# A change to a kernel

A Trainium2 kernel in raw Bass. Each change is traced through the code before it is run; then its result is given, and at the end why.

## The inputs

From the reference program:

~~~python
kernel_name = 'mk_flamingo_gated_d1_seqx_r8_68d43a'
~~~

The reference program's inputs, by name, type and shape:

~~~text
x: float32 [32, 128, 128]
ctx_1024: float32 [32, 128, 128]
g_xattn: float32 [1]
g_ffn: float32 [1]
L0_xattn_Wq: float32 [128, 128]
L0_xattn_bq: float32 [128]
L0_xattn_Wk: float32 [128, 128]
L0_xattn_bk: float32 [128]
L0_xattn_Wv: float32 [128, 128]
L0_xattn_bv: float32 [128]
L0_xattn_Wo: float32 [128, 128]
L0_xattn_bo: float32 [128]
L0_ffn_w_gate: int32 [384, 128]
L0_ffn_w_up: int32 [384, 128]
L0_ffn_w_down: int32 [128, 384]
~~~

## The kernel

This version passes the check below. Parts that the changes do not touch are left out, as marked.

~~~python
from contextlib import ExitStack
import concourse.bass as bass
from concourse import mybir
F32 = mybir.dt.float32
F32R = mybir.dt.float32r
BF16 = mybir.dt.bfloat16
I32 = mybir.dt.int32
ALU = mybir.AluOpType
ACT = mybir.ActivationFunctionType
AX = mybir.AxisListType.X
D = 128
S = 128
HD = 8
GRP = 4
HPG = 4
HEADS = GRP * HPG
ROWS = HPG * HD
NSLOT = 3
KROWS = NSLOT * ROWS
SEQ = 2
T = SEQ * S
HID_T = 3
PAIRS = HEADS // 2
VW = HD + 1
EPS = 1e-5
W_SCALE = 1.0 / 127.0
LEAD = 5
SCORE_SCALE = float(HD) ** -0.5
DMA = 16
HI = 0
LO = {"q": 2, "k": 1}
COPY = {"q": 1, "k": 2}
class Step:
    def __init__(self, i, p, blocks):
        self.i, self.p, self.blocks = i, p, blocks
        self.n = 2 * i + p
    def block(self, k):
        return 2 * self.i + (self.p + k)
    def par(self, k):
        return (self.p + k) % 2
    def half(self, k):
        return self.i + (self.p + k) // 2
    def has(self, k):
        return not isinstance(self.n, int) or 0 <= self.n + k < self.blocks
def build(nc, x, ctx_in, g_xattn, g_ffn, Wq, bq, Wk, bk, Wv, bv, Wo, bo, w_gate, w_up, w_down, out):
    NB = x.shape[0] // SEQ
    x_v = x.rearrange("(n b) t c -> n t b c", b=SEQ)
    c_v = ctx_in.rearrange("(n b) t c -> n t b c", b=SEQ)
    out_v = out.rearrange("(n b) t c -> n t b c", b=SEQ)
    with ExitStack() as stack:
        def sb(name, shape, dt=F32):
            return stack.enter_context(nc.sbuf_tensor(name, shape, dt))
        totals = {}
        def sem(name, total):
            s = stack.enter_context(nc.semaphore(name))
            totals[s] = total
            return s
        def wait(eng, s, count):
            if isinstance(count, int):
                count = min(count, totals[s])
                if count <= 0:
                    return
            eng.wait_ge(s, count)
        w_nat = sb("w_nat", [D, 4, D])
# ... lines 65 to 67 left out
        dn_nat = sb("dn_nat", [D, HID_T, D])
        wqT, wkT, wvT, woT = (sb(n, [D, D]) for n in ("wqT", "wkT", "wvT", "woT"))
        guT = sb("guT", [D, 2, HID_T, D])
        dnT = sb("dnT", [D, HID_T, D])
        ident = sb("ident", [D, D])
        ident_bf = sb("ident_bf", [D, D], BF16)
        head_sel = sb("head_sel", [D, HEADS, D], BF16)
        b_row = sb("b_row", [1, 2, D])
        b_row_p = sb("b_row_p", [1, 2, D])
        b_col = sb("b_col", [D, 2])
        b_grp = sb("b_grp", [ROWS, 2, GRP])
        one = sb("one", [1, 1])
        bv_col = sb("bv_col", [D, 1])
        bv_wide = sb("bv_wide", [D, D])
        bo_all = sb("bo_all", [D, D])
        gates = sb("gates", [D, 2])
        tanh_x = sb("tanh_x", [D, 1])
# ... lines 85 to 90 left out
        x_res = sb("x_res", [S, 2, SEQ, D])
# ... lines 92 to 97 left out
        k_new = sb("k_new", [KROWS, GRP, T], F32R)
        plain = {w: sb(f"{w}_plain", [KROWS, 2, GRP, T], F32R) for w in "qk"}
        wide = {w: sb(f"{w}_wide", [KROWS, 2, GRP, HPG, T], F32R) for w in "qk"}
# ... lines 101 to 103 left out
        neg_max_T = sb("neg_max_T", [D, SEQ, S], BF16)
        probs = sb("probs", [S, 2, HPG * S])
        o_raw = sb("o_raw", [D, 2, 2, S])
        o_inv = sb("o_inv", [S, 2, 2, GRP])
        o_tok = sb("o_tok", [S, D])
        oT = sb("oT", [D, S])
        x1 = sb("x1", [S, 2, SEQ, D])
        xn2 = sb("xn2", [S, SEQ, D])
# ... lines 112 to 117 left out
        def bank(name):
            return stack.enter_context(nc.psum_tensor(name, [128, 512], F32))
        ps_a = bank("ps_a")
        ps_b = bank("ps_b")
        ps_o = bank("ps_o")
        ps_t = bank("ps_t")
        ps_s = bank("ps_s")
        ps_k = bank("ps_k")
        ps_q = bank("ps_q")
        ps_m = bank("ps_m")
        ffn_bank = [ps_m, ps_k, ps_m]
        ps_s_bf = ps_s[:, :].bitcast(BF16)
        BT = NB * SEQ
        w_attn_in = sem("w_attn_in", 4 * DMA)
        w_ffn_in = sem("w_ffn_in", 3 * DMA)
        small_in = sem("small_in", 6 * DMA)
        x_loaded = [sem(f"x_loaded{i}", NB // 2 * DMA) for i in range(2)]
        c_loaded = [sem(f"c_loaded{i}", NB // 2 * DMA) for i in range(2)]
        res_loaded = [sem(f"res_loaded{i}", NB // 2 * DMA) for i in range(2)]
        WD = HPG * DMA
        k_copied = sem("k_copied", NB * DMA)
        plain_landed = {w: [sem(f"{w}_plain_landed{i}", NB // 2 * DMA) for i in range(2)] for w in "qk"}
        wide_landed = {w: [sem(f"{w}_wide_landed{i}", NB // 2 * WD) for i in range(2)] for w in "qk"}
        stored = [sem(f"stored{i}", NB // 2 * DMA) for i in range(2)]
        ident_set = sem("ident_set", 3)
        cleared = {"k": sem("k_cleared", 2), "q": sem("q_cleared", 2)}
        rows_set = sem("rows_set", 3)
        consts_set = sem("consts_set", 6)
        ffn_w_f32 = sem("ffn_w_f32", 2)
        tanh_ready = sem("tanh_ready", 2)
        attn_w_turned = sem("attn_w_turned", 1)
        attn_w_ready = sem("attn_w_ready", 6)
# ... lines 150 to 155 left out
        b_done = sem("b_done", BT * GRP)
# ... lines 157 to 167 left out
        xn2_turned = sem("xn2_turned", NB)
        max_T_ready = sem("max_T_ready", BT)
# ... lines 170 to 174 left out
        hi_ready = {w: sem(f"{w}_hi_ready", NB * GRP) for w in "qk"}
# ... lines 176 to 181 left out
        lo_ready = {w: sem(f"{w}_lo_ready", NB * GRP) for w in "qk"}
# ... lines 183 to 186 left out
        o_inv_done = sem("o_inv_done", 2 * BT)
        o_tok_ready = sem("o_tok_ready", 2 * BT)
        x1_ready = sem("x1_ready", BT)
# ... lines 190 to 193 left out
        xn2_ready = sem("xn2_ready", NB)
        res_ready = sem("res_ready", NB)
        h_ready = sem("h_ready", NB * HID_T)
        def run(eng, step, first, last, loop_first, loop_last):
            for n in range(first, loop_first):
                step(Step(n // 2, n % 2, NB))
            with eng.Fori(loop_first // 2, (loop_last + 1) // 2) as i:
                for p in range(2):
                    step(Step(i, p, NB))
            for n in range(loop_last + 1, last + 1):
                step(Step(n // 2, n % 2, NB))
        FIRST, LAST = -3, NB + 2
        LOOP_FIRST, LOOP_LAST = 6, NB - 5
        block = stack.enter_context(nc.Block())
        @block.sync
        def _(sp):
            def load_inputs(st, k):
                n, p = st.block(k), st.par(k)
                wait(sp, xn_ready, n - 1)
                sp.dma_start(x_in[:, p], x_v[n]).then_inc(x_loaded[p], DMA)
                wait(sp, xc_turned, n - 1)
                sp.dma_start(c_in[:, p], c_v[n]).then_inc(c_loaded[p], DMA)
            def load_residual(st):
                if st.has(1):
                    wait(sp, x1_ready, SEQ * st.n)
                    sp.dma_start(x_res[:, st.par(1)], x_v[st.block(1)]).then_inc(res_loaded[st.par(1)], DMA)
            def step(st):
                n, p = st.n, st.p
                if st.has(-3):
                    wait(sp, x2_ready, n - 2)
                    sp.dma_start(out_v[st.block(-3)], x2[:, st.par(-3)]).then_inc(stored[st.par(-3)], DMA)
                def widen(w, src):
                    if isinstance(n, int) and n < 0:
                        wait(sp, cleared[w], n + 3)
                    for j in range(HPG):
                        sp.dma_start(wide[w][j:KROWS:HPG, p, :, j, :].bitcast(F32),
                                     src[j:KROWS:HPG].bitcast(F32)).then_inc(wide_landed[w][p], DMA)
                def copy_slot(w, tile, landed):
                    sp.dma_start(tile[ROWS * COPY[w]:ROWS * (COPY[w] + 1)].bitcast(F32),
                                 tile[0:ROWS].bitcast(F32)).then_inc(landed, DMA)
                if st.has(2):
                    wait(sp, lo_ready["k"], GRP * (n + 3))
                    copy_slot("k", k_new, k_copied)
                    wait(sp, k_copied, DMA * (n + 3))
                    widen("k", k_new[:, :, :])
                if st.has(4):
                    load_inputs(st, 4)
                load_residual(st)
                if st.has(2):
                    wait(sp, b_done, 8 * (n + 1))
                    sp.dma_start(plain["k"][:, p].bitcast(F32), k_new[:, :, :].bitcast(F32)
                                 ).then_inc(plain_landed["k"][p], DMA)
                    wait(sp, lo_ready["q"], GRP * (n + 3))
                    copy_slot("q", plain["q"][:, p], plain_landed["q"][p])
                    wait(sp, plain_landed["q"][p], DMA * (st.half(2) + 1))
                    widen("q", plain["q"][:, p])
            load_inputs(Step(0, 0, NB), 0)
            sp.dma_start(w_nat[:, 0, :], Wq).then_inc(w_attn_in, DMA)
            sp.dma_start(w_nat[:, 1, :], Wk).then_inc(w_attn_in, DMA)
            sp.dma_start(w_nat[:, 2, :], Wv).then_inc(w_attn_in, DMA)
            sp.dma_start(w_nat[:, 3, :], Wo).then_inc(w_attn_in, DMA)
            sp.dma_start(b_row[:, 0, :], bq.unsqueeze(0)).then_inc(small_in, DMA)
            sp.dma_start(b_row[:, 1, :], bk.unsqueeze(0)).then_inc(small_in, DMA)
            sp.dma_start(bv_col[:, :], bv.unsqueeze(1)).then_inc(small_in, DMA)
            sp.dma_start(bo_all[:, :], bo.partition_broadcast(D)).then_inc(small_in, DMA)
            sp.dma_start(gates[:, 0:1], g_xattn.partition_broadcast(D)).then_inc(small_in, DMA)
            sp.dma_start(gates[:, 1:2], g_ffn.partition_broadcast(D)).then_inc(small_in, DMA)
            sp.dma_start(gu_int[:, 0], w_gate.rearrange("(t p) d -> p t d", p=D)).then_inc(w_ffn_in, DMA)
            sp.dma_start(gu_int[:, 1], w_up.rearrange("(t p) d -> p t d", p=D)).then_inc(w_ffn_in, DMA)
            sp.dma_start(dn_int[:, :, :], w_down.rearrange("p (t d) -> p t d", t=HID_T)).then_inc(w_ffn_in, DMA)
            run(sp, step, FIRST, LAST, LOOP_FIRST, LOOP_LAST)
            for p in range(2):
                sp.wait_ge(stored[p], NB // 2 * DMA)
        @block.gpsimd
        def _(pool):
            def normalise(which, src, dst, ready, n):
                wait(pool, var_ready[which], n + 1)
                pool.tensor_tensor(rstd[:, which, :], var_eps[:, which, :], neg_half[:, :],
                                   ALU.pow).then_inc(rstd_done[which], 1)
                wait(pool, rstd_done[which], n + 1)
                pool.tensor_tensor(dst[:, :, :], src,
                                   mean_var[:, which, :, 0].unsqueeze(2).to_broadcast([S, SEQ, D]),
                                   ALU.subtract).then_inc(centred[which], 1)
                wait(pool, centred[which], n + 1)
                pool.tensor_tensor(dst[:, :, :], dst[:, :, :],
                                   rstd[:, which, :].unsqueeze(2).to_broadcast([S, SEQ, D]),
                                   ALU.mult).then_inc(ready, 1)
            def step(st):
                n = st.n
                if st.has(3):
                    wait(pool, xc_turned, n + 3)
                    normalise(0, x_in[:, st.par(3)], xn, xn_ready, st.block(3))
                if st.has(0):
                    wait(pool, res_loaded[st.par(0)], DMA * (st.half(0) + 1))
                    pool.tensor_tensor(x_res[:, st.p], x_res[:, st.p],
                                       out_bias[:, :].unsqueeze(1).to_broadcast([S, SEQ, D]),
                                       ALU.add).then_inc(res_ready, 1)
                if st.has(-2):
                    for c in range(HID_T):
                        at = HID_T * (n - 2) + c
                        wait(pool, gated_done, at + 1)
                        wait(pool, down_done, n - 2)
                        pool.tensor_tensor(hT[:, c, :], gated[:, c, :], up[:, c, :], ALU.mult).then_inc(h_ready, 1)
                if st.has(-1):
                    wait(pool, xn2_turned, n - 1)
                    normalise(1, x1[:, st.par(-1)], xn2, xn2_ready, st.block(-1))
            pool.memset(ident[:, :], 0.0).then_inc(ident_set, 1)
            pool.wait_ge(ident_set, 1)
            pool.affine_select(out=ident[:, :], in_=ident[:, :], compare_op=ALU.not_equal, fill=1.0, base=0,
                               pattern=[[-1, D]], channel_multiplier=1).then_inc(ident_set, 1)
            pool.memset(neg_half[:, :], -0.5).then_inc(ident_set, 1)
            pool.wait_ge(ident_set, 3)
            pool.memset(wide["q"][:, 0].bitcast(F32), 0.0).then_inc(cleared["q"], 1)
            step(Step(-2, 1, NB))
            step(Step(-1, 0, NB))
            pool.memset(wide["q"][:, 1].bitcast(F32), 0.0).then_inc(cleared["q"], 1)
            step(Step(-1, 1, NB))
            pool.wait_ge(bias_ready, 1)
            run(pool, step, 0, LAST, LOOP_FIRST, LOOP_LAST)
        @block.vector
        def _(dve):
            def moments(which, src, m, used):
                wait(dve, used, m)
                for b in range(SEQ):
                    dve.bn_stats(stats[:, which, b, :], src[:, b, :]).then_inc(stats_done[which], 1)
                wait(dve, stats_done[which], SEQ * (m + 1))
                dve.memset(wait_word[:, :], 0.0)
                for b in range(SEQ):
                    dve.bn_aggr(mean_var[:, which, b, :], stats[:, which, b, :]).then_inc(mean_var_done[which], 1)
                wait(dve, mean_var_done[which], SEQ * (m + 1))
                dve.tensor_scalar(var_eps[:, which, :], mean_var[:, which, :, 1], EPS, None,
                                  ALU.add).then_inc(var_ready[which], 1)
            def step(st):
                n, p = st.n, st.p
                for u in range(8):
# ... lines 329 to 344 left out
                    if u == 1 and st.has(-3):
                        wait(dve, down_done, n - 2)
                        wait(dve, stored[st.par(-3)], DMA * st.half(-3))
                        dve.tensor_tensor(x2[:, st.par(-3)], ps_m[:, 0:T].rearrange("p (s d) -> p s d", s=SEQ),
                                          x1[:, st.par(-3)], ALU.add).then_inc(x2_ready, 1)
                    if g == 1 and st.has(-1):
                        wait(dve, proj_done, seq - 1)
                        wait(dve, res_ready, n)
                        wait(dve, x2_ready, n - 2)
                        dve.tensor_tensor(x1[:, st.par(-1), b, :], ps_s[:, 0:D], x_res[:, st.par(-1), b, :],
                                          ALU.add).then_inc(x1_ready, 1)
                    if g == 2 and st.has(b - 1):
# ... lines 357 to 361 left out
                        for i in range(2):
                            dve.reciprocal(o_inv[:, i], o_v[:, :, i, :, VW * i + HD]).then_inc(o_inv_done, 1)
                        wait(dve, o_inv_done, 2 * t + 2)
                        wait(dve, otok_turned, t)
                        for i in range(2):
                            dve.tensor_tensor(tok_v[:, :, :, i, :], o_v[:, :, i, :, VW * i:VW * i + HD],
                                              o_inv[:, i].unsqueeze(3).to_broadcast([S, 2, GRP, HD]),
                                              ALU.mult).then_inc(o_tok_ready, 1)
                    if split:
                        wait(dve, max_done, GRP * (nxt + 1))
                        wait(dve, max_turned, nxt)
                        dve.tensor_copy(neg_max_bf[:, 0, :], neg_max[:, ahead % 2, :]).then_inc(max_hi, 1)
                    if u in (4, 5, 6) and st.has(-2):
# ... lines 375 to 377 left out
                        dve.scalar_tensor_tensor(out=gated[:, u - 4, :], in0=th[:, u - 4, :], scalar=1.0,
                                                 in1=ffn_bank[u - 4][:, 0:T], op0=ALU.add,
                                                 op1=ALU.mult).then_inc(gated_done, 1)
                    if u == 5 and st.has(-1):
                        wait(dve, x1_ready, SEQ * n)
                        moments(1, x1[:, st.par(-1)], n - 1, xn2_ready)
                    for w, c, src, tile, at in (("k", 1, ps_k, k_new, (2, 2, 3, 3)),
                                                ("q", 0, ps_q, plain["q"][:, p], (4, 4, 7, 7))):
# ... lines 386 to 398 left out
            dve.memset(ps_o[:, :], 0.0).then_inc(consts_set, 1)
            dve.memset(v_ones[:, :, :, :, :], 1.0).then_inc(consts_set, 1)
            dve.memset(neg_max_T[:, :, :], 0.0).then_inc(consts_set, 1)
            dve.wait_ge(ident_set, 2)
            dve.tensor_copy(ident_bf[:, :], ident[:, :]).then_inc(consts_set, 1)
            dve.wait_ge(consts_set, 5)
            dve.tensor_tensor(head_sel[:, :, :], ident_bf[:, 0:HEADS].unsqueeze(2).to_broadcast([D, HEADS, D]),
                              ident_bf[:, HEADS:2 * HEADS].unsqueeze(2).to_broadcast([D, HEADS, D]),
                              ALU.add).then_inc(consts_set, 1)
            dve.wait_ge(small_in, 6 * DMA)
            for w in range(2):
                dve.tensor_copy(b_row_p[:, w, :].rearrange("p (g d j) -> p g j d", g=GRP, d=HD),
                                b_row[:, w, :].rearrange("p (g j d) -> p g j d", g=GRP, d=HD)
                                ).then_inc(rows_set, 1)
            dve.tensor_copy(bv_wide[:, :], bv_col[:, 0:1].to_broadcast([D, D])).then_inc(rows_set, 1)
            dve.memset(wide["k"][:, 0].bitcast(F32), 0.0).then_inc(cleared["k"], 1)
            dve.wait_ge(attn_w_turned, 1)
            dve.wait_ge(tanh_ready, 2)
            for w, wT in enumerate((wqT, wkT)):
                dve.tensor_copy(wT[:, :].rearrange("p (g d j) -> p g j d", g=GRP, d=HD),
                                ps_k[:, D * w:D * (w + 1)].rearrange("p (g j d) -> p g j d", g=GRP, d=HD)
                                ).then_inc(attn_w_ready, 1)
            dve.tensor_copy(wvT[:, :], ps_k[:, 2 * D:3 * D]).then_inc(attn_w_ready, 1)
            dve.tensor_scalar(woT[:, :], ps_k[:, 3 * D:4 * D], tanh_x[:, :], None, ALU.mult).then_inc(attn_w_ready, 1)
            dve.tensor_copy(b_col[:, :], ps_m[:, 0:2]).then_inc(attn_w_ready, 1)
            dve.tensor_copy(b_grp[:, :, :], ps_m[0:ROWS, 2:2 + 2 * GRP].rearrange("p (w g) -> p w g", w=2)
                            ).then_inc(attn_w_ready, 1)
            dve.wait_ge(bias_summed, 1)
            dve.scalar_tensor_tensor(out=out_bias[:, :], in0=bo_all[:, :], scalar=tanh_x[:, :], in1=ps_a[:, 0:D],
                                     op0=ALU.mult, op1=ALU.add).then_inc(bias_ready, 1)
            step(Step(-2, 1, NB))
            step(Step(-1, 0, NB))
            dve.wait_ge(ffn_w_turned, 1)
            dve.tensor_scalar(dnT[:, :, :], ps_t[:, 0:HID_T * D].rearrange("p (t d) -> p t d", t=HID_T),
                              tanh_f[:, :], 0.5, ALU.mult, ALU.mult).then_inc(dn_w_ready, 1)
            dve.memset(wide["k"][:, 1].bitcast(F32), 0.0).then_inc(cleared["k"], 1)
            run(dve, step, -1, LAST, LOOP_FIRST, LOOP_LAST)
        @block.scalar
        def _(act):
            def step(st):
                n, p = st.n, st.p
                for u in range(8):
# ... lines 441 to 465 left out
                    if g == 3 and st.has((b + 1) // SEQ):
                        wait(act, max_turned, seq + 2)
                        wait(act, b_done, GRP * seq)
                        act.copy(neg_max_T[0:2 * HEADS, 1 - b, :], ps_s_bf[0:2 * HEADS, 0:S]).then_inc(max_T_ready, 1)
# ... lines 470 to 491 left out
                    if u in (2, 3) and st.has(2):
                        wait(act, q_done, n + 3)
                        wait(act, a_done, 8 * (n + 1))
                        for gg in (0, 1) if u == 2 else (2, 3):
                            rows = slice(ROWS * gg, ROWS * (gg + 1))
                            act.activation(plain["q"][0:ROWS, p, gg, :], ps_q[rows, 0:T], ACT.Identity,
                                           bias=b_col[rows, 0:1]).then_inc(hi_ready["q"], 1)
            act.wait_ge(small_in, 6 * DMA)
            act.activation(tanh_x[:, :], gates[:, 0:1], ACT.Tanh).then_inc(tanh_ready, 1)
            act.activation(tanh_f[:, :], gates[:, 1:2], ACT.Tanh).then_inc(tanh_ready, 1)
            act.wait_ge(w_ffn_in, 3 * DMA)
            act.activation(gu_nat[:, :, :, :], gu_int[:, :, :, :], ACT.Copy, scale=W_SCALE).then_inc(ffn_w_f32, 1)
            act.activation(dn_nat[:, :, :], dn_int[:, :, :], ACT.Copy, scale=W_SCALE).then_inc(ffn_w_f32, 1)
            act.wait_ge(consts_set, 6)
            act.wait_ge(attn_w_ready, 6)
            step(Step(-2, 1, NB))
            step(Step(-1, 0, NB))
# ... lines 509 to 514 left out
        def _(pe):
            def values(n, b, g, par):
                seq = SEQ * n + b
                wait(pe, exp_done, GRP * seq + g + 1)
                if g == 0:
                    wait(pe, o_raw_ready, seq)
                    wait(pe, v_ready, n + 1)
                for jj in range(2):
                    pair = 2 * g + jj
                    r, c = pair // GRP, pair % GRP
                    mm = pe.matmul(ps_o[32 * c:32 * c + 2 * VW, r * 2 * S:(r + 1) * 2 * S],
                                   v_ones[:, par, b, 2 * pair:2 * pair + 2, :],
                                   probs[:, g % 2, jj * 2 * S:(jj + 1) * 2 * S], start=True, stop=True)
                mm.then_inc(av_done, 1)
# ... lines 529 to 541 left out
            def step(st):
                n, p = st.n, st.p
                for u in range(8):
# ... lines 545 to 550 left out
                    if st.has(0):
# ... lines 552 to 554 left out
                        wait(pe, exp_done, slot)
                        pe.matmul(ps_b[:, :], plain["k"][:, p, g, b * S:(b + 1) * S],
                                  wide["q"][:, p, g, :, b * S:(b + 1) * S],
                                  start=True, stop=False, skip_group_check=True)
                        wait(pe, max_T_ready, seq + 1)
                        for j in range(HPG):
                            mm = pe.matmul(ps_b[:, S * j:S * (j + 1)], head_sel[:, HPG * g + j, :],
                                           neg_max_T[:, b, :], start=False, stop=(j == HPG - 1),
                                           skip_group_check=True)
                        mm.then_inc(b_done, 1)
# ... lines 565 to 576 left out
                    if g == 1 and st.has(b - 1):
# ... lines 578 to 581 left out
                        for r in range(2):
                            for i in range(2):
                                mm = pe.transpose(ps_t[:, (2 * r + i) * S:(2 * r + i + 1) * S], o_raw[:, r, i, :],
                                                  ident[:, :])
                        mm.then_inc(o_turned, 1)
                    if g == 3 and st.has((b + 1) // SEQ):
                        wait(pe, max_split, seq + 2)
                        wait(pe, x1_ready, t)
                        wait(pe, max_T_ready, seq + 1)
                        pe.transpose(ps_s_bf[0:2 * HEADS, 0:S],
                                     neg_max_bf[:, :, :].rearrange("p w h -> p (w h)"),
# ... lines 593 to 596 left out
                    if u == 4 and st.has(1):
                        wait(pe, xcT_ready, n + 2)
                        wait(pe, oT_ready, SEQ * n)
                        for s in range(SEQ):
                            mm = pe.matmul(ps_t[:, D * s:D * (s + 1)], xcT[:, st.par(1), 1, S * s:S * (s + 1)],
                                           wvT[:, :], start=True, stop=True)
                        mm.then_inc(v_done, 1)
                    if g == 0 and st.has(-1):
                        wait(pe, oT_ready, seq - 1)
                        wait(pe, x1_ready, seq - 2)
                        wait(pe, max_T_ready, seq + 1)
                        pe.matmul(ps_s[:, 0:D], oT[:, :], woT[:, :], start=True, stop=True).then_inc(proj_done, 1)
                    if u == 0 and st.has(-3):
                        wait(pe, h_ready, HID_T * (n - 2))
# ... lines 611 to 651 left out
            pe.wait_ge(w_attn_in, 4 * DMA)
            for w in range(4):
                pe.transpose(ps_k[:, D * w:D * (w + 1)], w_nat[:, w, :], ident[:, :])
            pe.wait_ge(rows_set, 3)
            pe.wait_ge(consts_set, 6)
# ... lines 657 to 662 left out
            mm.then_inc(attn_w_turned, 1)
            pe.wait_ge(attn_w_ready, 6)
            pe.matmul(ps_a[:, 0:D], bv_wide[:, :], woT[:, :], start=True, stop=True).then_inc(bias_summed, 1)
            step(Step(-2, 1, NB))
            step(Step(-1, 0, NB))
            pe.wait_ge(ffn_w_f32, 2)
            for t in range(HID_T):
                for w in range(2):
                    pe.transpose((ps_b, ps_m)[w][:, D * t:D * (t + 1)], gu_nat[:, w, t, :], ident[:, :])
                mm = pe.transpose(ps_t[:, D * t:D * (t + 1)], dn_nat[:, t, :], ident[:, :])
            mm.then_inc(ffn_w_turned, 1)
            pe.wait_ge(bias_ready, 1)
            pe.wait_ge(dn_w_ready, 1)
# ... lines 676 to 678 left out
INPUTS = ["x", "ctx_1024", "g_xattn", "g_ffn", "L0_xattn_Wq", "L0_xattn_bq", "L0_xattn_Wk", "L0_xattn_bk",
          "L0_xattn_Wv", "L0_xattn_bv", "L0_xattn_Wo", "L0_xattn_bo", "L0_ffn_w_gate", "L0_ffn_w_up",
          "L0_ffn_w_down"]
def kernel(**inputs):
# ... lines 683 to 687 left out
    for name in INPUTS:
        a = np.ascontiguousarray(inputs[name])
        arrays[f"in_{name}"] = a
        args.append(nc.dram_tensor(f"in_{name}", a.shape, mybir.dt.from_np(a.dtype), kind="ExternalInput").ap())
    shape = arrays["in_x"].shape
    out = nc.dram_tensor("out_x", shape, F32, kind="ExternalOutput").ap()
# ... lines 694 to 697 left out
~~~

## The check

Each version is built for the chip and then run in the instruction-level simulator with its race detector on. The run must end, and the outputs must be finite and agree with the reference within bounds. A version can fail by a data race, a semaphore race, a deadlock, NaN or inf, wrong values, a read of memory that it has not written, or a refusal by the build. The simulator fills memory that was never written with NaN and refuses most reads of bytes that still belong to an earlier tile.

## Change 1, to the kernel above

~~~diff
--- before.py
+++ after.py
@@ -17,6 +17,7 @@
 ROWS = HPG * HD
 NSLOT = 3
 KROWS = NSLOT * ROWS
+MROWS = KROWS + 2
 SEQ = 2
 T = SEQ * S
 HID_T = 3
@@ -24,7 +25,7 @@
 VW = HD + 1
 EPS = 1e-5
 W_SCALE = 1.0 / 127.0
-LEAD = 5
+LEAD = 7
 SCORE_SCALE = float(HD) ** -0.5
 DMA = 16
 HI = 0
@@ -71,7 +72,6 @@
         dnT = sb("dnT", [D, HID_T, D])
         ident = sb("ident", [D, D])
         ident_bf = sb("ident_bf", [D, D], BF16)
-        head_sel = sb("head_sel", [D, HEADS, D], BF16)
         b_row = sb("b_row", [1, 2, D])
         b_row_p = sb("b_row_p", [1, 2, D])
         b_col = sb("b_col", [D, 2])
@@ -96,12 +96,12 @@
         xn = sb("xn", [S, SEQ, D])
         xcT = sb("xcT", [D, 2, 2, T])
         k_new = sb("k_new", [KROWS, GRP, T], F32R)
-        plain = {w: sb(f"{w}_plain", [KROWS, 2, GRP, T], F32R) for w in "qk"}
-        wide = {w: sb(f"{w}_wide", [KROWS, 2, GRP, HPG, T], F32R) for w in "qk"}
+        plain = {w: sb(f"{w}_plain", [r, 2, GRP, T], F32R) for w, r in (("q", KROWS), ("k", MROWS))}
+        wide = {w: sb(f"{w}_wide", [r, 2, GRP, HPG, T], F32R) for w, r in (("q", MROWS), ("k", KROWS))}
         v_ones = sb("v_ones", [S, 2, SEQ, HEADS, VW])
         neg_max = sb("neg_max", [S, 2, HEADS])
         neg_max_bf = sb("neg_max_bf", [S, 2, HEADS], BF16)
-        neg_max_T = sb("neg_max_T", [D, SEQ, S], BF16)
+        neg_max_T = sb("neg_max_T", [2 * HEADS, SEQ, S], F32R)
         probs = sb("probs", [S, 2, HPG * S])
         o_raw = sb("o_raw", [D, 2, 2, S])
         o_inv = sb("o_inv", [S, 2, 2, GRP])
@@ -128,9 +128,11 @@
         ffn_bank = [ps_m, ps_k, ps_m]
         ps_s_bf = ps_s[:, :].bitcast(BF16)
         BT = NB * SEQ
-        w_attn_in = sem("w_attn_in", 4 * DMA)
+        w_qk_in = sem("w_qk_in", 2 * DMA)
+        b_qk_in = sem("b_qk_in", 2 * DMA)
+        w_vo_in = sem("w_vo_in", 2 * DMA)
         w_ffn_in = sem("w_ffn_in", 3 * DMA)
-        small_in = sem("small_in", 6 * DMA)
+        small_in = sem("small_in", 4 * DMA)
         x_loaded = [sem(f"x_loaded{i}", NB // 2 * DMA) for i in range(2)]
         c_loaded = [sem(f"c_loaded{i}", NB // 2 * DMA) for i in range(2)]
         res_loaded = [sem(f"res_loaded{i}", NB // 2 * DMA) for i in range(2)]
@@ -138,15 +140,19 @@
         k_copied = sem("k_copied", NB * DMA)
         plain_landed = {w: [sem(f"{w}_plain_landed{i}", NB // 2 * DMA) for i in range(2)] for w in "qk"}
         wide_landed = {w: [sem(f"{w}_wide_landed{i}", NB // 2 * WD) for i in range(2)] for w in "qk"}
+        max_landed = [sem(f"max_landed{b}", NB * 2 * DMA) for b in range(SEQ)]
         stored = [sem(f"stored{i}", NB // 2 * DMA) for i in range(2)]
         ident_set = sem("ident_set", 3)
         cleared = {"k": sem("k_cleared", 2), "q": sem("q_cleared", 2)}
-        rows_set = sem("rows_set", 3)
-        consts_set = sem("consts_set", 6)
+        rows_set = sem("rows_set", 2)
+        bv_set = sem("bv_set", 1)
+        consts_set = sem("consts_set", 5)
         ffn_w_f32 = sem("ffn_w_f32", 2)
         tanh_ready = sem("tanh_ready", 2)
-        attn_w_turned = sem("attn_w_turned", 1)
-        attn_w_ready = sem("attn_w_ready", 6)
+        qk_w_turned = sem("qk_w_turned", 1)
+        qk_w_ready = sem("qk_w_ready", 4)
+        vo_w_turned = sem("vo_w_turned", 1)
+        vo_w_ready = sem("vo_w_ready", 2)
         bias_summed = sem("bias_summed", 1)
         bias_ready = sem("bias_ready", 1)
         ffn_w_turned = sem("ffn_w_turned", 1)
@@ -184,7 +190,7 @@
         mean_var_done = [sem("mean_var1_done", BT), sem("mean_var2_done", BT)]
         var_ready = [sem("var1_ready", NB), sem("var2_ready", NB)]
         gated_done = sem("gated_done", NB * HID_T)
-        o_inv_done = sem("o_inv_done", 2 * BT)
+        o_inv_done = sem("o_inv_done", BT)
         o_tok_ready = sem("o_tok_ready", 2 * BT)
         x1_ready = sem("x1_ready", BT)
         x2_ready = sem("x2_ready", NB)
@@ -202,7 +208,7 @@
                     step(Step(i, p, NB))
             for n in range(loop_last + 1, last + 1):
                 step(Step(n // 2, n % 2, NB))
-        FIRST, LAST = -3, NB + 2
+        LAST = NB + 2
         LOOP_FIRST, LOOP_LAST = 6, NB - 5
         block = stack.enter_context(nc.Block())
         @block.sync
@@ -213,15 +219,14 @@
                 sp.dma_start(x_in[:, p], x_v[n]).then_inc(x_loaded[p], DMA)
                 wait(sp, xc_turned, n - 1)
                 sp.dma_start(c_in[:, p], c_v[n]).then_inc(c_loaded[p], DMA)
-            def load_residual(st):
-                if st.has(1):
-                    wait(sp, x1_ready, SEQ * st.n)
-                    sp.dma_start(x_res[:, st.par(1)], x_v[st.block(1)]).then_inc(res_loaded[st.par(1)], DMA)
             def step(st):
                 n, p = st.n, st.p
                 if st.has(-3):
                     wait(sp, x2_ready, n - 2)
                     sp.dma_start(out_v[st.block(-3)], x2[:, st.par(-3)]).then_inc(stored[st.par(-3)], DMA)
+                if st.has(0):
+                    wait(sp, x1_ready, SEQ * (n - 1))
+                    sp.dma_start(x_res[:, p], x_v[st.block(0)]).then_inc(res_loaded[p], DMA)
                 def widen(w, src):
                     if isinstance(n, int) and n < 0:
                         wait(sp, cleared[w], n + 3)
@@ -236,32 +241,32 @@
                     copy_slot("k", k_new, k_copied)
                     wait(sp, k_copied, DMA * (n + 3))
                     widen("k", k_new[:, :, :])
+                    wait(sp, lo_ready["q"], GRP * (n + 3))
+                    copy_slot("q", plain["q"][:, p], plain_landed["q"][p])
                 if st.has(4):
                     load_inputs(st, 4)
-                load_residual(st)
                 if st.has(2):
                     wait(sp, b_done, 8 * (n + 1))
-                    sp.dma_start(plain["k"][:, p].bitcast(F32), k_new[:, :, :].bitcast(F32)
+                    sp.dma_start(plain["k"][0:KROWS, p].bitcast(F32), k_new[:, :, :].bitcast(F32)
                                  ).then_inc(plain_landed["k"][p], DMA)
-                    wait(sp, lo_ready["q"], GRP * (n + 3))
-                    copy_slot("q", plain["q"][:, p], plain_landed["q"][p])
                     wait(sp, plain_landed["q"][p], DMA * (st.half(2) + 1))
                     widen("q", plain["q"][:, p])
             load_inputs(Step(0, 0, NB), 0)
-            sp.dma_start(w_nat[:, 0, :], Wq).then_inc(w_attn_in, DMA)
-            sp.dma_start(w_nat[:, 1, :], Wk).then_inc(w_attn_in, DMA)
-            sp.dma_start(w_nat[:, 2, :], Wv).then_inc(w_attn_in, DMA)
-            sp.dma_start(w_nat[:, 3, :], Wo).then_inc(w_attn_in, DMA)
-            sp.dma_start(b_row[:, 0, :], bq.unsqueeze(0)).then_inc(small_in, DMA)
-            sp.dma_start(b_row[:, 1, :], bk.unsqueeze(0)).then_inc(small_in, DMA)
+            sp.dma_start(w_nat[:, 1, :], Wk).then_inc(w_qk_in, DMA)
+            sp.dma_start(b_row[:, 1, :], bk.unsqueeze(0)).then_inc(b_qk_in, DMA)
+            sp.dma_start(w_nat[:, 0, :], Wq).then_inc(w_qk_in, DMA)
+            sp.dma_start(b_row[:, 0, :], bq.unsqueeze(0)).then_inc(b_qk_in, DMA)
+            load_inputs(Step(0, 1, NB), 0)
+            sp.dma_start(w_nat[:, 2, :], Wv).then_inc(w_vo_in, DMA)
+            sp.dma_start(w_nat[:, 3, :], Wo).then_inc(w_vo_in, DMA)
+            sp.dma_start(gates[:, 0:1], g_xattn.partition_broadcast(D)).then_inc(small_in, DMA)
+            sp.dma_start(gates[:, 1:2], g_ffn.partition_broadcast(D)).then_inc(small_in, DMA)
             sp.dma_start(bv_col[:, :], bv.unsqueeze(1)).then_inc(small_in, DMA)
             sp.dma_start(bo_all[:, :], bo.partition_broadcast(D)).then_inc(small_in, DMA)
-            sp.dma_start(gates[:, 0:1], g_xattn.partition_broadcast(D)).then_inc(small_in, DMA)
-            sp.dma_start(gates[:, 1:2], g_ffn.partition_broadcast(D)).then_inc(small_in, DMA)
             sp.dma_start(gu_int[:, 0], w_gate.rearrange("(t p) d -> p t d", p=D)).then_inc(w_ffn_in, DMA)
             sp.dma_start(gu_int[:, 1], w_up.rearrange("(t p) d -> p t d", p=D)).then_inc(w_ffn_in, DMA)
             sp.dma_start(dn_int[:, :, :], w_down.rearrange("p (t d) -> p t d", t=HID_T)).then_inc(w_ffn_in, DMA)
-            run(sp, step, FIRST, LAST, LOOP_FIRST, LOOP_LAST)
+            run(sp, step, -2, LAST, LOOP_FIRST, LOOP_LAST)
             for p in range(2):
                 sp.wait_ge(stored[p], NB // 2 * DMA)
         @block.gpsimd
@@ -280,6 +285,9 @@
                                    ALU.mult).then_inc(ready, 1)
             def step(st):
                 n = st.n
+                if st.has(-2):
+                    wait(pool, xn2_turned, n - 2)
+                    normalise(1, x1[:, st.par(-2)], xn2, xn2_ready, st.block(-2))
                 if st.has(3):
                     wait(pool, xc_turned, n + 3)
                     normalise(0, x_in[:, st.par(3)], xn, xn_ready, st.block(3))
@@ -294,18 +302,17 @@
                         wait(pool, gated_done, at + 1)
                         wait(pool, down_done, n - 2)
                         pool.tensor_tensor(hT[:, c, :], gated[:, c, :], up[:, c, :], ALU.mult).then_inc(h_ready, 1)
-                if st.has(-1):
-                    wait(pool, xn2_turned, n - 1)
-                    normalise(1, x1[:, st.par(-1)], xn2, xn2_ready, st.block(-1))
             pool.memset(ident[:, :], 0.0).then_inc(ident_set, 1)
             pool.wait_ge(ident_set, 1)
             pool.affine_select(out=ident[:, :], in_=ident[:, :], compare_op=ALU.not_equal, fill=1.0, base=0,
                                pattern=[[-1, D]], channel_multiplier=1).then_inc(ident_set, 1)
             pool.memset(neg_half[:, :], -0.5).then_inc(ident_set, 1)
             pool.wait_ge(ident_set, 3)
-            pool.memset(wide["q"][:, 0].bitcast(F32), 0.0).then_inc(cleared["q"], 1)
+            pool.memset(wide["k"][:, 0].bitcast(F32), 0.0).then_inc(cleared["k"], 1)
             step(Step(-2, 1, NB))
             step(Step(-1, 0, NB))
+            pool.memset(wide["q"][:, 0].bitcast(F32), 0.0).then_inc(cleared["q"], 1)
+            pool.memset(wide["k"][:, 1].bitcast(F32), 0.0).then_inc(cleared["k"], 1)
             pool.memset(wide["q"][:, 1].bitcast(F32), 0.0).then_inc(cleared["q"], 1)
             step(Step(-1, 1, NB))
             pool.wait_ge(bias_ready, 1)
@@ -347,7 +354,7 @@
                         wait(dve, stored[st.par(-3)], DMA * st.half(-3))
                         dve.tensor_tensor(x2[:, st.par(-3)], ps_m[:, 0:T].rearrange("p (s d) -> p s d", s=SEQ),
                                           x1[:, st.par(-3)], ALU.add).then_inc(x2_ready, 1)
-                    if g == 1 and st.has(-1):
+                    if g == 3 and st.has(-1):
                         wait(dve, proj_done, seq - 1)
                         wait(dve, res_ready, n)
                         wait(dve, x2_ready, n - 2)
@@ -359,13 +366,13 @@
                         wait(dve, o_tok_ready, 2 * t)
                         o_v = ps_t[:, :].rearrange("p (r i c w) -> p r i c w", r=2, i=2, c=GRP)
                         tok_v = o_tok[:, :].rearrange("p (r c i d) -> p r c i d", r=2, c=GRP, i=2)
-                        for i in range(2):
-                            dve.reciprocal(o_inv[:, i], o_v[:, :, i, :, VW * i + HD]).then_inc(o_inv_done, 1)
-                        wait(dve, o_inv_done, 2 * t + 2)
+                        den = bass.AP(ps_t[:, :].tensor, HD, [ps_t[:, :].ap[0], [2 * S, 2], [S + VW, 2], [32, GRP]])
+                        dve.reciprocal(o_inv[:, :, :, :], den).then_inc(o_inv_done, 1)
+                        wait(dve, o_inv_done, t + 1)
                         wait(dve, otok_turned, t)
                         for i in range(2):
                             dve.tensor_tensor(tok_v[:, :, :, i, :], o_v[:, :, i, :, VW * i:VW * i + HD],
-                                              o_inv[:, i].unsqueeze(3).to_broadcast([S, 2, GRP, HD]),
+                                              o_inv[:, :, i, :].unsqueeze(3).to_broadcast([S, 2, GRP, HD]),
                                               ALU.mult).then_inc(o_tok_ready, 1)
                     if split:
                         wait(dve, max_done, GRP * (nxt + 1))
@@ -378,11 +385,11 @@
                         dve.scalar_tensor_tensor(out=gated[:, u - 4, :], in0=th[:, u - 4, :], scalar=1.0,
                                                  in1=ffn_bank[u - 4][:, 0:T], op0=ALU.add,
                                                  op1=ALU.mult).then_inc(gated_done, 1)
-                    if u == 5 and st.has(-1):
+                    if u == 7 and st.has(-1):
                         wait(dve, x1_ready, SEQ * n)
                         moments(1, x1[:, st.par(-1)], n - 1, xn2_ready)
                     for w, c, src, tile, at in (("k", 1, ps_k, k_new, (2, 2, 3, 3)),
-                                                ("q", 0, ps_q, plain["q"][:, p], (4, 4, 7, 7))):
+                                                ("q", 0, ps_q, plain["q"][:, p], (4, 4, 5, 5))):
                         for gg in range(GRP):
                             if at[gg] == u and st.has(2):
                                 wait(dve, hi_ready[w], GRP * (n + 3))
@@ -398,40 +405,36 @@
             dve.memset(one[:, :], 1.0).then_inc(consts_set, 1)
             dve.memset(ps_o[:, :], 0.0).then_inc(consts_set, 1)
             dve.memset(v_ones[:, :, :, :, :], 1.0).then_inc(consts_set, 1)
-            dve.memset(neg_max_T[:, :, :], 0.0).then_inc(consts_set, 1)
+            dve.memset(plain["k"][KROWS:MROWS].bitcast(F32), 1.0).then_inc(consts_set, 1)
             dve.wait_ge(ident_set, 2)
             dve.tensor_copy(ident_bf[:, :], ident[:, :]).then_inc(consts_set, 1)
-            dve.wait_ge(consts_set, 5)
-            dve.tensor_tensor(head_sel[:, :, :], ident_bf[:, 0:HEADS].unsqueeze(2).to_broadcast([D, HEADS, D]),
-                              ident_bf[:, HEADS:2 * HEADS].unsqueeze(2).to_broadcast([D, HEADS, D]),
-                              ALU.add).then_inc(consts_set, 1)
-            dve.wait_ge(small_in, 6 * DMA)
+            step(Step(-2, 1, NB))
+            dve.wait_ge(b_qk_in, 2 * DMA)
             for w in range(2):
                 dve.tensor_copy(b_row_p[:, w, :].rearrange("p (g d j) -> p g j d", g=GRP, d=HD),
                                 b_row[:, w, :].rearrange("p (g j d) -> p g j d", g=GRP, d=HD)
                                 ).then_inc(rows_set, 1)
-            dve.tensor_copy(bv_wide[:, :], bv_col[:, 0:1].to_broadcast([D, D])).then_inc(rows_set, 1)
-            dve.memset(wide["k"][:, 0].bitcast(F32), 0.0).then_inc(cleared["k"], 1)
-            dve.wait_ge(attn_w_turned, 1)
-            dve.wait_ge(tanh_ready, 2)
+            dve.wait_ge(qk_w_turned, 1)
             for w, wT in enumerate((wqT, wkT)):
                 dve.tensor_copy(wT[:, :].rearrange("p (g d j) -> p g j d", g=GRP, d=HD),
-                                ps_k[:, D * w:D * (w + 1)].rearrange("p (g j d) -> p g j d", g=GRP, d=HD)
-                                ).then_inc(attn_w_ready, 1)
-            dve.tensor_copy(wvT[:, :], ps_k[:, 2 * D:3 * D]).then_inc(attn_w_ready, 1)
-            dve.tensor_scalar(woT[:, :], ps_k[:, 3 * D:4 * D], tanh_x[:, :], None, ALU.mult).then_inc(attn_w_ready, 1)
-            dve.tensor_copy(b_col[:, :], ps_m[:, 0:2]).then_inc(attn_w_ready, 1)
+                                ps_q[:, D * w:D * (w + 1)].rearrange("p (g j d) -> p g j d", g=GRP, d=HD)
+                                ).then_inc(qk_w_ready, 1)
+            dve.tensor_copy(b_col[:, :], ps_m[:, 0:2]).then_inc(qk_w_ready, 1)
             dve.tensor_copy(b_grp[:, :, :], ps_m[0:ROWS, 2:2 + 2 * GRP].rearrange("p (w g) -> p w g", w=2)
-                            ).then_inc(attn_w_ready, 1)
+                            ).then_inc(qk_w_ready, 1)
+            step(Step(-1, 0, NB))
+            dve.wait_ge(small_in, 4 * DMA)
+            dve.tensor_copy(bv_wide[:, :], bv_col[:, 0:1].to_broadcast([D, D])).then_inc(bv_set, 1)
+            dve.wait_ge(vo_w_turned, 1)
+            dve.wait_ge(tanh_ready, 2)
+            dve.tensor_copy(wvT[:, :], ps_t[:, 0:D]).then_inc(vo_w_ready, 1)
+            dve.tensor_scalar(woT[:, :], ps_t[:, D:2 * D], tanh_x[:, :], None, ALU.mult).then_inc(vo_w_ready, 1)
             dve.wait_ge(bias_summed, 1)
             dve.scalar_tensor_tensor(out=out_bias[:, :], in0=bo_all[:, :], scalar=tanh_x[:, :], in1=ps_a[:, 0:D],
                                      op0=ALU.mult, op1=ALU.add).then_inc(bias_ready, 1)
-            step(Step(-2, 1, NB))
-            step(Step(-1, 0, NB))
             dve.wait_ge(ffn_w_turned, 1)
-            dve.tensor_scalar(dnT[:, :, :], ps_t[:, 0:HID_T * D].rearrange("p (t d) -> p t d", t=HID_T),
+            dve.tensor_scalar(dnT[:, :, :], ps_s[:, 0:HID_T * D].rearrange("p (t d) -> p t d", t=HID_T),
                               tanh_f[:, :], 0.5, ALU.mult, ALU.mult).then_inc(dn_w_ready, 1)
-            dve.memset(wide["k"][:, 1].bitcast(F32), 0.0).then_inc(cleared["k"], 1)
             run(dve, step, -1, LAST, LOOP_FIRST, LOOP_LAST)
         @block.scalar
         def _(act):
@@ -463,10 +466,17 @@
                         wait(act, o_turned, t)
                         act.copy(o_raw[:, :, :, :], ps_o[:, :].rearrange("p (r i q) -> p r i q", r=2, i=2)
                                  ).then_inc(o_raw_ready, 1)
-                    if g == 3 and st.has((b + 1) // SEQ):
+                    if g == 1 and st.has((b + 1) // SEQ):
+                        m, pp = st.block((b + 1) // SEQ), st.par((b + 1) // SEQ)
                         wait(act, max_turned, seq + 2)
-                        wait(act, b_done, GRP * seq)
-                        act.copy(neg_max_T[0:2 * HEADS, 1 - b, :], ps_s_bf[0:2 * HEADS, 0:S]).then_inc(max_T_ready, 1)
+                        wait(act, max_landed[1 - b], 2 * DMA * m)
+                        act.copy(neg_max_T[:, 1 - b, :], ps_s_bf[0:2 * HEADS, 0:S]).then_inc(max_T_ready, 1)
+                        wait(act, max_T_ready, seq + 2)
+                        for part in range(2):
+                            act.dma_start(wide["q"][KROWS + part:KROWS + part + 1, pp, :, :, (1 - b) * S:(2 - b) * S
+                                                    ].bitcast(F32),
+                                          neg_max_T[HEADS * part:HEADS * (part + 1), 1 - b, :].bitcast(F32)
+                                          ).then_inc(max_landed[1 - b], DMA)
                     if g == 3 and st.has(b - 1):
                         wait(act, otok_turned, t + 1)
                         wait(act, proj_done, t)
@@ -496,16 +506,16 @@
                             rows = slice(ROWS * gg, ROWS * (gg + 1))
                             act.activation(plain["q"][0:ROWS, p, gg, :], ps_q[rows, 0:T], ACT.Identity,
                                            bias=b_col[rows, 0:1]).then_inc(hi_ready["q"], 1)
-            act.wait_ge(small_in, 6 * DMA)
+            step(Step(-2, 1, NB))
+            act.wait_ge(consts_set, 5)
+            act.wait_ge(qk_w_ready, 4)
+            step(Step(-1, 0, NB))
+            act.wait_ge(small_in, 4 * DMA)
             act.activation(tanh_x[:, :], gates[:, 0:1], ACT.Tanh).then_inc(tanh_ready, 1)
             act.activation(tanh_f[:, :], gates[:, 1:2], ACT.Tanh).then_inc(tanh_ready, 1)
             act.wait_ge(w_ffn_in, 3 * DMA)
             act.activation(gu_nat[:, :, :, :], gu_int[:, :, :, :], ACT.Copy, scale=W_SCALE).then_inc(ffn_w_f32, 1)
             act.activation(dn_nat[:, :, :], dn_int[:, :, :], ACT.Copy, scale=W_SCALE).then_inc(ffn_w_f32, 1)
-            act.wait_ge(consts_set, 6)
-            act.wait_ge(attn_w_ready, 6)
-            step(Step(-2, 1, NB))
-            step(Step(-1, 0, NB))
             act.wait_ge(ffn_w_turned, 1)
             for w in range(2):
                 act.copy(guT[:, w, :, :], (ps_b, ps_m)[w][:, 0:HID_T * D].rearrange("p (t d) -> p t d", t=HID_T)
@@ -552,16 +562,12 @@
                         if u == 0:
                             wait(pe, plain_landed["k"][p], DMA * (st.half(0) + 1))
                             wait(pe, wide_landed["q"][p], WD * (st.half(0) + 1))
+                        if g == 0:
+                            wait(pe, max_landed[b], 2 * DMA * (n + 1))
                         wait(pe, exp_done, slot)
                         pe.matmul(ps_b[:, :], plain["k"][:, p, g, b * S:(b + 1) * S],
                                   wide["q"][:, p, g, :, b * S:(b + 1) * S],
-                                  start=True, stop=False, skip_group_check=True)
-                        wait(pe, max_T_ready, seq + 1)
-                        for j in range(HPG):
-                            mm = pe.matmul(ps_b[:, S * j:S * (j + 1)], head_sel[:, HPG * g + j, :],
-                                           neg_max_T[:, b, :], start=False, stop=(j == HPG - 1),
-                                           skip_group_check=True)
-                        mm.then_inc(b_done, 1)
+                                  start=True, stop=True).then_inc(b_done, 1)
                     if u == 0 and st.has(-1):
                         values(n - 1, 1, GRP - 1, st.par(-1))
                     elif u > 0 and st.has(0):
@@ -584,9 +590,9 @@
                                 mm = pe.transpose(ps_t[:, (2 * r + i) * S:(2 * r + i + 1) * S], o_raw[:, r, i, :],
                                                   ident[:, :])
                         mm.then_inc(o_turned, 1)
-                    if g == 3 and st.has((b + 1) // SEQ):
+                    if g == 1 and st.has((b + 1) // SEQ):
                         wait(pe, max_split, seq + 2)
-                        wait(pe, x1_ready, t)
+                        wait(pe, x1_ready, seq - 2)
                         wait(pe, max_T_ready, seq + 1)
                         pe.transpose(ps_s_bf[0:2 * HEADS, 0:S],
                                      neg_max_bf[:, :, :].rearrange("p w h -> p (w h)"),
@@ -601,10 +607,10 @@
                             mm = pe.matmul(ps_t[:, D * s:D * (s + 1)], xcT[:, st.par(1), 1, S * s:S * (s + 1)],
                                            wvT[:, :], start=True, stop=True)
                         mm.then_inc(v_done, 1)
-                    if g == 0 and st.has(-1):
+                    if g == 2 and st.has(-1):
                         wait(pe, oT_ready, seq - 1)
                         wait(pe, x1_ready, seq - 2)
-                        wait(pe, max_T_ready, seq + 1)
+                        wait(pe, max_T_ready, seq + 2)
                         pe.matmul(ps_s[:, 0:D], oT[:, :], woT[:, :], start=True, stop=True).then_inc(proj_done, 1)
                     if u == 0 and st.has(-3):
                         wait(pe, h_ready, HID_T * (n - 2))
@@ -649,27 +655,33 @@
                                               ident[:, :])
                         mm.then_inc(xc_turned, 1)
             pe.wait_ge(ident_set, 2)
-            pe.wait_ge(w_attn_in, 4 * DMA)
-            for w in range(4):
-                pe.transpose(ps_k[:, D * w:D * (w + 1)], w_nat[:, w, :], ident[:, :])
-            pe.wait_ge(rows_set, 3)
-            pe.wait_ge(consts_set, 6)
+            pe.wait_ge(w_qk_in, 2 * DMA)
+            for w in range(2):
+                pe.transpose(ps_q[:, D * w:D * (w + 1)], w_nat[:, w, :], ident[:, :])
+            pe.wait_ge(consts_set, 5)
+            pe.wait_ge(rows_set, 2)
             for w in range(2):
                 pe.matmul(ps_m[:, w:w + 1], b_row_p[0:1, w, :], one[0:1, 0:1], start=True, stop=True)
                 for g in range(GRP):
                     at = 2 + GRP * w + g
                     mm = pe.matmul(ps_m[0:ROWS, at:at + 1], b_row_p[0:1, w, ROWS * g:ROWS * (g + 1)],
                                    one[0:1, 0:1], start=True, stop=True)
-            mm.then_inc(attn_w_turned, 1)
-            pe.wait_ge(attn_w_ready, 6)
+            mm.then_inc(qk_w_turned, 1)
+            step(Step(-2, 1, NB))
+            pe.wait_ge(w_vo_in, 2 * DMA)
+            for w in range(2):
+                mm = pe.transpose(ps_t[:, D * w:D * (w + 1)], w_nat[:, 2 + w, :], ident[:, :])
+            mm.then_inc(vo_w_turned, 1)
+            pe.wait_ge(qk_w_ready, 4)
+            step(Step(-1, 0, NB))
+            pe.wait_ge(vo_w_ready, 2)
+            pe.wait_ge(bv_set, 1)
             pe.matmul(ps_a[:, 0:D], bv_wide[:, :], woT[:, :], start=True, stop=True).then_inc(bias_summed, 1)
-            step(Step(-2, 1, NB))
-            step(Step(-1, 0, NB))
             pe.wait_ge(ffn_w_f32, 2)
             for t in range(HID_T):
                 for w in range(2):
                     pe.transpose((ps_b, ps_m)[w][:, D * t:D * (t + 1)], gu_nat[:, w, t, :], ident[:, :])
-                mm = pe.transpose(ps_t[:, D * t:D * (t + 1)], dn_nat[:, t, :], ident[:, :])
+                mm = pe.transpose(ps_s[:, D * t:D * (t + 1)], dn_nat[:, t, :], ident[:, :])
             mm.then_inc(ffn_w_turned, 1)
             pe.wait_ge(bias_ready, 1)
             pe.wait_ge(dn_w_ready, 1)
~~~

### Trace

1. The diff, in order.
 - Constants: `MROWS = 98`, `LEAD` 5 to 7.
 - SBUF: `head_sel` removed, `plain["k"]` and `wide["q"]` grow to 98 rows, `neg_max_T` becomes [32, 2, 128] F32R.
 - Semaphores: `w_attn_in`, `small_in`, `attn_w_turned` and `attn_w_ready` are split, `max_landed[b]` is new, and `o_inv_done` is halved.
 - SP: the `x_res` load moves to has(0), the q slot copy moves earlier, the load order changes, and the run starts at -2.
 - Pool: `normalise(1)` moves to has(-2). The memsets of `wide` are reordered and now include both halves of `wide["k"]`.
 - DVE: x1 moves to g == 3, `den` is one hand-built AP, moments(1) moves to u 7, and q lo moves to u 4 and 5. The prologue is interleaved, using `ps_q`, `ps_t` and `ps_s`.
 - ACT: the maxima copy moves to g == 1, followed by two DMAs into `wide["q"]` rows 96 and 97.
 - PE: the four `head_sel` matmuls go. The max transpose is at g == 1 and the projection at g == 2.

2. Algebra of the extra rows. `plain["k"][KROWS:MROWS]` is set to 1.0 from partition 96, rows 96 and 97. `wide["q"]` rows 96 and 97 hold the hi and lo maxima. Contraction over 98 rows adds 1*hi + 1*lo to each score, which the selector matmuls did before. Head order is g*4 + j on both sides: 16 partitions of 128 against [1, 4, 4, 128], both 2048 elements. The two shapes differ. The Trainium skill does not say whether the builder compares shape or element count, so a small refusal risk stays.

3. `den`: offset 8, strides 256 (r), 137 (i), 32 (c). The old read is r*256 + i*128 + c*32 + 9i + 8, which is the same address. Output `o_inv` is [S, r, i, c], read as `o_inv[:, :, i, :]`. One increment per t matches `t + 1` and total BT. Closed.

4. `max_landed` counts. At step n, b = 1 (u = 5) the DMA serves block n+1, half 0, and waits `2 * DMA * (n+1)`. For n = -1 that is 0, afterwards 32. PE at n = 0, u = 0 waits 32. At n = 0, b = 0 (u = 1), half 1 of block 0 waits 0 and raises `max_landed[1]` to 32; PE at u = 4 waits 32. At n = 6, u = 5, m = 7: wait 224, then 256, and PE at n = 7 waits 256. The last block ends at 32*NB, the total. Each pair is fully awaited before the next is issued, as the DMA page's rule on a shared semaphore demands.

5. Can the new DMA overwrite maxima that PE still reads? At step n, u = 5 the same parity was last read by block n-1, whose slot 8n-1 is followed by its exponential on ACT in an earlier step. For u = 1, block n-2 is older still. `neg_max_T[:, 1-b]` is rewritten only after `max_landed[1-b]`. Closed.

6. `ps_s` sharing. Max transpose at g 1 waits `x1_ready, seq - 2`; that is the count after the previous g 3. Projection at g 2 waits `max_T_ready, seq + 2`, which follows ACT's copy at g 1. DVE x1 at g 3 waits `proj_done, seq - 1`. For seq = 5 the counts are 3, 7, 4. Consistent and acyclic.

7. Second norm. x1 for block n-1 ends at u 7, then moments(1) waits `xn2_ready, n-1`, produced by Pool at the start of step n for block n-2. Pool needs `var_ready` of block n-2 from step n-1. No cycle in printed lines. The `x_res` load at n waits `x1_ready, 2(n-1)`, meaning block n-2 has been consumed. Closed.

8. Prologue banks. Q and K weights go to `ps_q`, biases to `ps_m`, and DVE raises `qk_w_ready` to 4 before PE's step n = -2. V and O weights go to `ps_t` after step -3, down weights to `ps_s`. `bv_set`, `vo_w_ready` and `dn_w_ready` guard the readers. The banks of the input transposes are left out.

9. Who first writes `wide["q"][96:98, 0]`? Pool: `pool.memset(wide["q"][:, 0]...)`, all 98 rows, now issued after `step(Step(-2, 1))` (n = -3) and `step(Step(-1, 0))` (n = -2). ACT: at n = -1, b = 1, g = 1, m = 0, pp = 0, the DMA writes rows 96 and 97 for columns 0 to 127 of each head. Is the DMA ordered after the memset? ACT's printed waits there are `max_turned >= 1`, `max_landed[0] >= 0` (skipped) and `max_T_ready >= 1`. None is `cleared["q"]`.

10. Indirect chains. `max_turned` 1 comes from `max_split`, maxima of sequence 0, and A matmuls of block 0. The A operands are `plain["q"]` with `wide["k"]`; `wide["k"][:, 0]` needs only `cleared["k"]` 1, raised before the q memset. SP at n = -2 performs the k widening and `copy_slot("q", ...)`, and also the load of block 2 and the `plain["k"]` copy, all before `wait(sp, cleared["q"], 1)` in `widen("q", ...)`. So those results carry no order after the q memset. `wide_landed["q"]` is awaited in print by PE at n = 0, u = 0, too late. `cleared["k"]` 2 follows the q memset on Pool, but gates block 1, whose A matmuls come at n = 0.

11. Another chain: `xn_ready` 3 comes from Pool's step n = -1, after the memsets. It helps only if PE, DVE or ACT waits for it before u = 5 of n = -1. Moments for block 2 need only `xn_ready` 2, from before the memset, if DVE takes block n+3 in step n as Pool's order implies. The transposes of block 2 are in left-out lines. The weights were moved off `ps_k` while step -3 now runs beside them, which suggests that the transposes use `ps_k`. That bank holds K until u 3 and the FFN part read at u 5, so u 6 or 7 is the likely place, after the DMA. The chain probably does not exist.

12. Same check for parity 1: the first DMA there is at n = 0, u = 5, after PE has consumed `xn_ready` 3 in n = -1. Half 1 of parity 0 at n = 0, u = 1 is likewise ordered. Only the first pair of row DMAs is exposed.

13. Weighing. Counts, banks and algebra close. The weak place is the memset of `wide["q"][:, 0]` on Pool against ACT's first maxima DMA, two writers of rows 96 and 97 with no printed wait between them. The old code had SP as the only later writer, with its `cleared` wait. A left-out transpose placed early could close it, so certainty is limited; the DMA's shape is a lesser risk. The forecast is a data race.

Verdict before the run: it fails with a data race (chance of passing: 39 in 100).

### Result

The version failed with a data race.

~~~text
RaceCondition: Single-core race (core 0)
WRITE(q_wide) without proper synchronization with prior op WRITE(q_wide) which is Pool instruction #16, but this WRITE is only synchronized with Pool instructions through #15. The current op is SDMA packets on HWDGE queue of Activation (qActDynamicHW) engines 0,1,2,3,4,5,6,7,8,9,10,11,12,13,14,15 (#0 on engine 0).
Prior Instruction I-443 :  PL Memset out=[dt.float32@q_wide_set:[[8192, 98], [1, 4096]]] mode=Const constant=0  update:S[q_cleared]++1
Current Instruction I-2145 : ACT DMACopy wait:S[max_T_ready]>=1 out=[dt.float32@q_wide_set+786432:[[8192, 1], [256, 16], [1, 128]]] in=[dt.float32@neg_max_T_set:[[256, 16], [1, 1], [1, 128]]] queue=qActDynamicHW mode=Copy oob_is_err=True cce_op=AluOpType.bypass single_packet=False ant_dge_precooked=False  update:S[max_landed0]+=16
~~~

## Trying a fix

Steps 9 and 10 found it: Pool #16 (I-443), the memset of `wide["q"][:, 0]`, is unordered before ACT's row DMA I-2145, into row 96 (offset 786432 = 96*8192), which waits only `max_T_ready` 1. A repair needs a `cleared["q"]` wait on ACT, likewise explicit for parity 1.

~~~diff
--- before.py
+++ after.py
@@ -473,4 +473,6 @@
                         act.copy(neg_max_T[:, 1 - b, :], ps_s_bf[0:2 * HEADS, 0:S]).then_inc(max_T_ready, 1)
                         wait(act, max_T_ready, seq + 2)
+                        if isinstance(m, int) and m < 2:
+                            wait(act, cleared["q"], m + 1)
                         for part in range(2):
                             act.dma_start(wide["q"][KROWS + part:KROWS + part + 1, pp, :, :, (1 - b) * S:(2 - b) * S
~~~

Block 0 now waits for the first memset and block 1 for the second, before ACT issues either row DMA. Both Pool memsets precede Pool's step n = -1 and need nothing from the DMAs, so no cycle appears. Increment 2 follows increment 1 on Pool, and SP already waits in this form. The count stays within its total of 2. The remaining risk is a fault that the early stop hid, chiefly in left-out bank accesses. Chance of passing: 77 in 100.

The patched version passed the check.

The run confirms that the added wait cures the race under the check, though the patched version was not run on a chip. It gives up ACT's freedom to run ahead of Pool's memsets there. No run tested the parity 1 wait alone. "A repair needs" is too strong: an earlier q memset would likely serve.

## Why change 1 failed

The rule comes from the message: two writes to the same bytes need an order between them, and from two different queues that order is a chain of waits. In the original kernel SP was the only later writer of that tile, behind its `cleared` wait.

The missing order is real on a chip too. If the memset landed last, the maxima would be zero. That shift would likely cancel in the softmax unless an exponential overflowed, so the damage is unclear (not run).

The trace in hindsight. The forecast of the trace was right. Steps 9 and 10 decided it, and they hold. The build also went through, which closes the shape doubt of step 2.

Step 11 was a guess over left-out lines; the message settles it, since ACT knows Pool only up to the instruction before the memset.

Step 12, "Only the first pair of row DMAs is exposed", rests on left-out transposes. The message confirms only the DMA of row 96. The end of step 5 likewise leans on the unprinted exponential. The patched version also waits for the second memset before the first row DMAs of parity 1, so neither half depends on the order of step 12 any more.

To carry over. When rows are added to a tile and given a new writer on another queue, check every memset that covers those rows: either a chain of waits puts it before the new writer, or the memset leaves those rows out.
